# A change to a kernel

A Trainium2 kernel in raw Bass. Each change is traced through the code before it is run; then its result is given, and at the end why.

## The inputs

The reference program's inputs, by name, type and shape:

~~~text
x: float32 [2, 512, 128]
cond_1024: float32 [2, 128]
L0_cond_weight: float32 [128, 128]
L0_attn_w_qkv: float32 [384, 128]
L0_attn_w_out: float32 [128, 128]
L0_cond2_W_router: float32 [8, 256]
L0_cond2_router_bias: float32 [8]
L0_cond2_s_w1: float32 [2, 256, 128]
L0_cond2_s_w3: float32 [2, 256, 128]
L0_cond2_s_w2: float32 [2, 128, 256]
L0_cond2_r_w1: float32 [8, 128, 128]
L0_cond2_r_w2: float32 [8, 128, 128]
L0_ffn_W1: float32 [128, 32]
L0_ffn_b1: float32 [32]
L0_ffn_W2: float32 [32, 8]
L0_ffn_b2: float32 [8]
L0_ffn_Wa: float32 [8, 128, 512]
L0_ffn_Wb: float32 [8, 512, 128]
~~~

## The kernel

This version passes the check below. Parts that the changes do not touch are left out, as marked.

~~~python
import numpy as np
from contextlib import ExitStack
import concourse.bass as bass
from concourse import mybir
ALU = mybir.AluOpType
ACT = mybir.ActivationFunctionType
AX = mybir.AxisListType
F32 = mybir.dt.float32
F32R = mybir.dt.float32r
BF16 = mybir.dt.bfloat16
U32 = mybir.dt.uint32
P = 128
B, S, D = 2, 512, 128
NT = B * S
H, HD = 16, 8
HG = 4
NG = H // HG
GROUPS = B * NG
KB = S // P
# ... lines 20 to 26 left out
BANK = 512
EXPERTS, SHARED, HID_S, HID_R = 8, 2, 256, 128
ZONES, TOPZ, DFF, RH = 8, 3, 512, 32
SPREAD_UNITS = [[(j, qb, i * 2 * P) for i, qb in enumerate(blocks)] for blocks in ((0, 1), (2,), (3,)) for j in range(HG)]
PAIRED_UNITS = [[(2 * h2 + i, 1, i * 2 * P) for i in range(2)] for h2 in range(2)]
PAIRED_UNITS += [[(j, qb, 0)] for qb in (2, 3) for j in range(HG)] + [[(j, 0, j * P) for j in range(HG)]]
MX_UNITS = [SPREAD_UNITS if n < 2 else PAIRED_UNITS for n in range(GROUPS)]
MX_LIST = [(n, u) for n in range(GROUPS) for u in range(len(MX_UNITS[n]))]
RING_BANKS = (0, 1, 7)
SH_UNITS = SHARED * HID_S // P
EXP_UNITS = SH_UNITS + EXPERTS
ZM = DFF // P
FFN_UNITS = TOPZ * ZM
E_TOTAL = B * EXP_UNITS
UNITS = [u for b in range(B) for u in
         [("shared", b, i) for i in range(SH_UNITS)] + [("routed", b, e) for e in range(EXPERTS)]] + \
        [("zone", b, i) for b in range(B) for i in range(FFN_UNITS)]
N_UNITS = len(UNITS)
# ... lines 45 to 51 stand in the diff
def units_to(n, u=0):
    return sum(len(x) for x in MX_UNITS[:n]) + u
# ... lines 54 to 65 stand in the diff
    "invert last": [2],
    "normalise last": [4],
    "residual 1": [6],
    "gates 1": [10, 12, 12, 12],
    "x2 low": [15, 29],
    "choose zones": [17, 30],
    "weigh zones": [19, 31],
    "spread weights": [21, 33],
    "copy gates": [0, 14],
    "x1 high 1": [7],
    "exp 1": [10],
    "finish experts": [15, 26],
    "router tanh": [17, 28],
    "a high": [19, 20, 21, 31, 34, 37],
    "transpose gates": [2, 15],
    "turn sums": [2],
# ... lines 82 to 105 left out
EARLY = (NG - 1) * HG * HD
# ... lines 107 to 110 left out
def program(nc, io, scratch, out):
    ctx = ExitStack()
    with ctx:
        def sb(name, shape, dt=F32):
            return ctx.enter_context(nc.sbuf_tensor("t_" + name, shape, dt))
        def sem(name):
            return ctx.enter_context(nc.semaphore(name))
        psum = ctx.enter_context(nc.psum_tensor("psum", [P, 8, BANK], F32))
        ST, PV, QM = psum[:, 2:6, :], psum[:, 6, :], psum[:, 7, :]
        OUT, MISC = psum[:, 7, :], psum[:, 6, :]
        cond = sb("cond", [P, B])
        ys = sb("ys", [P, B])
        ys_sq = sb("ys_sq", [P, B])
        dvar = sb("dvar", [P, B])
        dexp = sb("dexp", [P, B])
        dinv = sb("dinv", [P, B])
        xT = sb("xT", [P, NT])
        small = sb("small", [P, W_END])
# ... lines 129 to 134 stand in the diff
        stacked = sb("stacked", [P, 2 * GROUPS, S], F32R)
        v_all = sb("v_all", [P, (GROUPS * KB * HG + 1) * VC])
        q_pad = [sb(f"q_pad{s}", [P, HG, S], F32R) for s in range(2)]
        k_two = [sb(f"k_pad{s}", [P, HG, S], F32R) for s in range(2)]
        row_max = [sb(f"row_max{s}", [P, KB, HG]) for s in range(2)]
        max_pad = [sb(f"max_pad{s}", [P, KB, P], BF16) for s in range(2)]
        probs = [sb(f"probs{s}", [P, 3, HG, BANK]) for s in range(2)]
        o_sb = [sb(f"o_sb{s}", [P, S]) for s in range(2)]
        packed_out = sb("packed_out", [P, S])
        packed_sum = sb("packed_sum", [P, S])
        sums = sb("sums", [P, B, S // HD])
        x1 = sb("x1", [P, NT])
        raw = sb("raw", [P, UP_COLS + DN_COLS])
        up_hi = sb("up_hi", [P, UP_COLS], F32R)
        up_lo = sb("up_lo", [P, UP_COLS], F32R)
        dn_hi = sb("dn_hi", [P, DN_COLS], F32R)
# ... lines 151 to 154 left out
        max_rows = [m[:, :, TOP:ROWS].rearrange("p k (j t) -> p k j t", t=2) for m in max_pad]
        p0 = probs[0][:].rearrange("p c j k -> p (c j k)")
        p1 = probs[1][:].rearrange("p c j k -> p (c j) k")
        consts, pattern, w_cond_sq = p0[:, 0:C_END], p0[:, 11 * BANK:12 * BANK], p1[:, 10, 0:D]
# ... lines 159 to 164 left out
        xc = raw[:, at:at + B * S].rearrange("p (b t) -> p b t", b=B)
# ... lines 166 to 180 left out
        gate_of = [f32_of(stacked[:, 2 * NG + e, :]) for e in range(EXPERTS)]
# ... lines 182 to 222 left out
        names = """
            ld_cond ld_xa ld_xb ld_x1 ld_wq ld_wk ld_wv ld_rota ld_rotb ld_sel ld_const ld_head ld_small ld_zones
            pads_early ys_ready sq_ready dsum_ready dinv_ready mod_ready exp_set dvar_ready cond_ready
            qk_ready v_ready v_copied rope_ready roped_ready hi_ready lo_ready sel_zero sel_ready causal_zero q1_zero k2_zero pads_zero ones_out q_last_ready q0_placed pj_copied v_ones
            const_ready rep_ready rep_copied mx_full mx_reduced mhi_ready m_ready qm_full qm_copied st_full
# ... lines 228 to 234 left out
        (ld_cond, ld_xa, ld_xb, ld_x1, ld_wq, ld_wk, ld_wv, ld_rota, ld_rotb, ld_sel, ld_const, ld_head, ld_small, ld_zones,
         pads_early, ys_ready, sq_ready, dsum_ready, dinv_ready, mod_ready, exp_set, dvar_ready, cond_ready,
         qk_ready, v_ready, v_copied, rope_ready, roped_ready, hi_ready, lo_ready, sel_zero, sel_ready, causal_zero, q1_zero, k2_zero, pads_zero, ones_out, q_last_ready, q0_placed, pj_copied,
         v_ones, const_ready, rep_ready, rep_copied, mx_full, mx_reduced, mhi_ready, m_ready, qm_full, qm_copied,
# ... lines 239 to 252 left out
        xc_ready = [sem(f"xc_ready{k}") for k in range(3)]
# ... lines 254 to 257 left out
        def up_cols(kind, i):
            if kind == "shared":
# ... lines 260 to 262 left out
        def dn_col(kind, i):
            return i * D if kind == "shared" else (SH_UNITS + i) * D
        chunks = [(up_hi, up_lo, c, c) for c in range(0, UP_COLS, S)] + \
                 [(dn_hi, dn_lo, c, UP_COLS + c) for c in range(0, DN_COLS, S)]
        def pair_of(i):
            r = i % RING
            return psum[:, 2 * r:2 * r + 2, :]
        def first_cond(h):
            return psum[:, 1 if h else 6, 0:S2]
        def first_turn(i, h):
            return psum[:, 2 + 2 * h + i, :].rearrange("p (t c) -> p t c", t=2)
        def first_stack(i, h):
            return psum[:, ((6, 7), (4, 5))[h][i], 0:S2]
# ... lines 276 to 290 left out
        def spill(queue, first, last, i, done):
            b = first // NG
            q = slice(32 * (first - b * NG), 32 * (last - b * NG))
# ... lines 294 to 304 left out
        def qm_bank(n):
            return ST[:, slot_of("exp", n - 1, STU - 1) + 1, :] if n else ring("lay", 0)
        def ring(*item):
            return psum[:, RING_BANKS[RING_ORDER.index(item) % len(RING_BANKS)], :]
        @block.sync
        def _(sp):
# ... lines 311 to 316 left out
            sp.dma_start(xT[:, cols(1)], io["xT"][:, cols(1)]).then_inc(ld_x1, 16)
            sp.dma_start(consts, io["consts"]).then_inc(ld_const, 16)
            sp.dma_start(head_mask[:], io["head"]).then_inc(ld_head, 16)
            sp.wait_ge(causal_zero, 1)
            sp.dma_start(causal[:, S - P:S], io["consts"][:, C_MASK:C_HEAD]).then_inc(ld_const, 16)
            def pad_q(n):
                s = n % 2
                if n >= 2:
                    sp.wait_ge(mx_full, units_to(n - 1) if n < 4 else units_to(n - 1) - 1)
                for j in range(HG):
                    q = head_rows(j)
                    sp.dma_start(f32_of(q_pad[s][q, j, :]), laid(n, 0)[q, :]).then_inc(q_padded[s], 16)
            def pad_k(n, pairs=(0, 1)):
                s = n % BUFS
                if n >= BUFS:
# ... lines 332 to 338 stand in the diff
                        sp.dma_start(f32_of(k_pad[s][q, j, 0:3 * P]), src).then_inc(k_padded[s][h2], 16)
            def set_ones(s):
                sp.dma_start(f32_of(k_pad[s][TOP:ROWS, :, :]), ones_dram.rearrange("(r j) t -> r j t", j=HG)
                             ).then_inc(ones_rows[s], 16)
            def load_k(n):
                sp.dma_start(f32_of(stacked[0:TOP, n, :]), laid(n, 1)).then_inc(ld_stack[n][1], 16)
            def load_q(n):
                if n >= BUFS:
                    sp.wait_ge(st_full, (n - 2) * STU)
                sp.dma_start(f32_of(q_mov[n % BUFS][0:TOP, :]), laid(n, 0)).then_inc(ld_stack[n][0], 16)
            def store_sums(n):
                sp.wait_ge(pv_copied, n + 1)
                sp.dma_start(scratch[n], o_sb[n % 2][:]).then_inc(stored[n % 2], 16)
            def load_experts(k):
                c = slice(k * S, (k + 1) * S)
# ... lines 354 to 357 left out
            def gather(b):
                n = NG * (b + 1) - b
                for s in range(2):
                    sp.wait_ge(stored[s], 16 * ((n + 1 - s) // 2))
                heads = scratch[b * NG:n].rearrange("g (j r) t -> (g j) r t", j=HG)
# ... lines 363 to 396 left out
            spill(sp, 2, NG, 0, spilled)
# ... lines 398 to 408 left out
            for n in range(GROUPS):
# ... lines 410 to 415 left out
                if n == 0:
                    spill(sp, NG, GROUPS, 0, spilled)
# ... lines 418 to 420 left out
                if n == 0:
                    spill(sp, NG, GROUPS, 1, spilled)
                if n == NG:
# ... lines 424 to 429 left out
                if n == NG - 1:
# ... lines 431 to 442 left out
            store_gates(0)
            spread_inverse(1)
            load_gates(0)
            sp.wait_ge(pv_full, GROUPS)
            for lo in range(0, ZONES, 4):
                sp.dma_start(zone_a[:, lo:lo + 4, :],
                             io["L0_ffn_Wa"][lo:lo + 4].rearrange("e p f -> p e f")).then_inc(ld_zones, 16)
                sp.dma_start(zone_b[:, lo:lo + 4, :].rearrange("p e (m d) -> p e m d", m=ZM),
                             io["L0_ffn_Wb"][lo:lo + 4].rearrange("e (m p) d -> p e m d", p=P)).then_inc(ld_zones, 16)
            store_gates(1)
            load_gates(1)
            for b in range(B):
                sp.wait_ge(y_ready, b + 1)
                sp.dma_start(out[:, cols(b)], y[:, b, :]).then_inc(stored_y, 16)
            sp.wait_ge(stored_y, 16 * B)
# ... lines 458 to 467 stand in the diff
            pool.wait_ge(dvar_ready, 1)
            G.tensor_tensor(dinv[:], dvar[:], dexp[:], ALU.pow).then_inc(dinv_ready, 1)
            G.memset(f32_of(k_pad[0][0:TOP]), 0.0).then_inc(pads_zero, 1)
            pool.wait_ge(lo_ready, 4)
            G.memset(v_all[:], 1.0).then_inc(v_ones, 1)
            G.memset(f32_of(k_pad[1][0:TOP]), 0.0).then_inc(pads_zero, 1)
            G.memset(max_pad[1][:], 0.0).then_inc(pads_early, 1)
            G.memset(ones_row[:], 1.0)
            G.memset(euler[:], float(np.e)).then_inc(euler_ready, 1)
            def split_low(k):
                hi, lo, c, at_ = chunks[k]
                pool.wait_ge(w_hi, k + 1)
                if k == UP_COLS // S:
                    for written in spilled:
                        pool.wait_ge(written, 2 * 16 * SPILLS)
                G.tensor_tensor(lo[:, c:c + S], raw[:, at_:at_ + S], f32_of(hi[:, c:c + S]),
                                ALU.subtract).then_inc(w_lo, 1)
            def turn(i):
                pool.wait_ge(pj_copied, i + 1)
                if i == 0:
                    pool.wait_ge(m_ready, 1)
                for t, o in enumerate((rope_c[i], rope_s[i])):
                    G.tensor_tensor(o.rearrange("p (h c) -> p h c", h=2),
                                    unrot[:, 2 * i + t, :].rearrange("p (h c) -> p h c", h=2),
                                    turns[:, :, t, :], ALU.mult).then_inc(rope_ready, 1)
            def turned(i):
                pool.wait_ge(rope_ready, 4 + 2 * i + 2)
                G.tensor_tensor(roped[:, i, :], rope_c[i], rope_s[i], ALU.add).then_inc(roped_ready, 1)
            def place_max(n):
                s = n % 2
                pool.wait_ge(mx_reduced, units_to(n + 1))
# ... lines 499 to 505 stand in the diff
                                ALU.subtract).then_inc(m_ready, 1)
            def spread_last_queries(n):
                pool.wait_ge(qm_copied, n + 1)
                if n == 0:
                    pool.wait_ge(ld_head, 16)
                    pool.wait_ge(rep_copied, 4)
                else:
                    pool.wait_ge(st_full, STU * n)
                    pool.wait_ge(ld_stack[n][0], 16)
                G.tensor_tensor(q_last[0:ROWS], f32_of(q_mov[n % BUFS][0:ROWS, 3 * P:S]).unsqueeze(1).broadcast_to([ROWS, HG, P]),
                                head_mask[0:ROWS].unsqueeze(2).broadcast_to([ROWS, HG, P]),
                                ALU.mult).then_inc(q_last_ready, 1)
            turn(0)
            turned(0)
            for n in range(GROUPS):
                for c in range(3):
# ... lines 522 to 524 left out
                    for o in ((0,) if c < 2 else (0, 2 * P)):
                        tri = probs[n % 2][:, c, :, o:o + P]
                        last = G.affine_select(out=tri, in_=tri, compare_op=ALU.is_ge, fill=0.0, base=0,
# ... lines 528 to 536 left out
                    if n == 0 and c:
# ... lines 538 to 541 left out
                        G.tensor_tensor(qk_lo[:, c - 1, :], roped[:, c - 1, :], f32_of(qk_hi[:, c - 1, :]),
# ... lines 543 to 545 left out
            for i in LO_POOL:
                if i == EXP_UNITS:
                    pool.wait_ge(x1_hi_ready, B)
                    G.tensor_tensor(x1_lo[:, 1, :], x1[:, cols(1)], f32_of(x1_hi[:, 1, :]),
# ... lines 550 to 555 left out
                G.tensor_tensor(h_lo[i % SLOTS], hidden[i % RING], f32_of(h_hi[i % SLOTS]),
                                ALU.subtract).then_inc(lo_done, 1)
            for b in range(B):
                pool.wait_ge(x1_ready, b + 1)
                pool.wait_ge(x2_ready, b + 1)
                G.tensor_tensor(x12[:, b, :], x1[:, cols(b)], x2[:, b, :], ALU.add).then_inc(x12_ready, 1)
# ... lines 562 to 564 left out
                G.tensor_tensor(zexp[:, b, :], euler[0:1, 0, 0:TOPZ], zdiff[:, b, :], ALU.pow).then_inc(z_exp, 1)
                for k in range(TOPZ):
                    z = b * TOPZ + k
                    w = zone_w[z % ZSLOTS]
                    zone = G.value_load(zidx[0:1, b, k:k + 1], min_val=0, max_val=ZONES - 1)
                    pool.wait_ge(a_hi, z + 1)
                    G.tensor_tensor(w[:, 1, :], zone_a[:, bass.ds(zone, 1), :], f32_of(w[:, 0, :]),
                                    ALU.subtract).then_inc(a_lo, 1)
                    G.tensor_copy(w[:, 2, :], zone_b[:, bass.ds(zone, 1), :]).then_inc(b_hi, 1)
                    pool.wait_ge(b_hi, z + 1)
                    G.tensor_tensor(w[:, 3, :], zone_b[:, bass.ds(zone, 1), :], f32_of(w[:, 2, :]),
                                    ALU.subtract).then_inc(b_lo, 1)
        @block.vector
        def _(dve):
# ... lines 579 to 591 left out
            V.tensor_scalar(xc[:, 0, 0:S2], first_cond(0), dinv[:, 0:1], None, ALU.mult).then_inc(xc_ready[0], 1)
# ... lines 593 to 602 left out
            def take_low(i, h):
                dve.wait_ge(hi_ready, 2 * h + i + 1)
                V.tensor_tensor(qk_lo[:, i, half(h)], roped[:, i, half(h)], f32_of(qk_hi[:, i, half(h)]),
                                ALU.subtract).then_inc(lo_ready, 1)
            def reduce_max(n, u):
                s = n % 2
                if u == 0 and n >= 2:
                    dve.wait_ge(m_ready, n - 1)
                dve.wait_ge(mx_full, units_to(n, u + 1))
                for j, qb, o in MX_UNITS[n][u]:
                    width = P * (qb + 1)
                    scores = ring("max", n, u)[:, o:o + width]
                    last = V.tensor_tensor_reduce(scores, scores,
                                                  causal[:, S - width:S], 1.0, 3 * BIG, ALU.add, ALU.max,
                                                  row_max[s][:, qb, j:j + 1])
                last.then_inc(mx_reduced, 1)
# ... lines 619 to 625 stand in the diff
                                ALU.subtract).then_inc(m_ready, 1)
            def invert(b):
                rows = EARLY if b else P
                dve.wait_ge(ld_sums, 16 * (b + 1))
                V.reciprocal(sums[0:rows, b, :], sums[0:rows, b, :]).then_inc(inv_ready, 1)
            def normalise(b):
                rows = EARLY if b else P
                dve.wait_ge(packed, 32 * (b + 1))
                V.tensor_tensor(packed_out[0:rows, :], packed_out[0:rows, :], packed_sum[0:rows, :],
                                ALU.mult).then_inc(onorm_ready, 1)
            def invert_last():
                dve.wait_ge(sums_turned, 1)
                V.reciprocal(inv_few[:], MISC[:, 0:KB * HG]).then_inc(few_ready, 1)
                dve.wait_ge(few_ready, 1)
                V.tensor_copy(inv_last[:], inv_few[:].rearrange("p (t j) -> p t j", t=KB).unsqueeze(3).broadcast_to(
                    [P, KB, HG, 32])).then_inc(last_inv, 1)
# ... lines 642 to 644 left out
            def residual(b):
                dve.wait_ge(proj_ready, b + 1)
                bank = ring("out", 0) if b == 0 else MISC
                V.tensor_tensor(x1[:, cols(b)], bank, xT[:, cols(b)], ALU.add).then_inc(x1_ready, 1)
            def take_outputs(n):
                dve.wait_ge(pv_full, n + 1)
                dve.wait_ge(stored[n % 2], 16 * (n // 2))
                V.tensor_copy(o_sb[n % 2][:], PV).then_inc(pv_copied, 1)
# ... lines 653 to 664 left out
            def gates(b, part):
# ... lines 666 to 675 left out
                elif part == 1:
# ... lines 677 to 685 left out
                elif part == 2:
# ... lines 687 to 722 left out
            def finish_hidden(i):
                kind, b, w = UNITS[i]
                r = i % RING
                if kind == "zone":
# ... lines 727 to 732 left out
                if kind == "shared":
# ... lines 734 to 778 left out
            for n, u in MX_LIST:
                reduce_max(n, u)
                if (n, u + 1) == (0, len(MX_UNITS[0])):
# ... lines 782 to 827 left out
        def _(act):
# ... lines 829 to 851 left out
            def place_q0(j, h):
# ... lines 853 to 855 left out
                A.activation(q_pad[0][0:TOP, j, half(h)], first_stack(0, h)[0:TOP, :], ACT.Identity,
                             scale=consts[0:TOP, C_HEAD + j:C_HEAD + j + 1]).then_inc(q0_placed, 1)
            def copy_k0(h):
                act.wait_ge(rep_ready, 2 * h + 2)
                A.copy(stacked[0:TOP, 0, half(h)], first_stack(1, h)[0:TOP, :]).then_inc(rep_copied, 1)
            def copy_q0(h):
                act.wait_ge(rep_ready, 2 * h + 1)
                A.copy(q_mov[0][0:TOP, half(h)], first_stack(0, h)[0:TOP, :]).then_inc(rep_copied, 1)
            def modulated(b, o, bank):
                act.wait_ge(cond_ready, 2 + b)
                act.wait_ge(dinv_ready, 1)
                A.activation(o, bank, ACT.Identity, scale=dinv[:, b:b + 1]).then_inc(xc_ready[1 + b], 1)
            def copy_v(b):
                act.wait_ge(v_ready, b + 1)
                if b == 0:
                    act.wait_ge(v_ones, 1)
# ... lines 872 to 878 stand in the diff
                at_ = slot_of("project", i)
                A.copy(unrot[:, 2 * i:2 * i + 2, :], ST[:, at_:at_ + 2, :]).then_inc(pj_copied, 1)
            def exp(n, u):
                s = n % 2
                c, h2 = divmod(u, 2)
                act.wait_ge(st_full, STU * n + u + 1)
                if n >= 2 and u == 0:
                    act.wait_ge(pv_full, n - 1)
                if n == 1 and u == 4:
                    act.wait_ge(roped_ready, 6)
                at_ = slot_of("exp", n, u)
                if c < 2:
                    w = S - c * P
                    o, scores = probs[s][:, c, 2 * h2:2 * h2 + 2, 0:w], ST[:, at_:at_ + 2, 0:w]
                elif h2 == 0:
# ... lines 894 to 902 left out
            def copy_pv(n):
# ... lines 904 to 906 left out
                A.copy(o_sb[n % 2][:], PV).then_inc(pv_copied, 1)
# ... lines 908 to 910 left out
            def activate(i):
                kind, b, w = UNITS[i]
# ... lines 913 to 916 left out
                if i >= RING:
                    if kind == "zone" or (kind == "routed" and i - RING not in LO_POOL):
# ... lines 919 to 921 left out
                if kind == "shared":
                    func, scale = ACT.Tanh, 0.5
                elif kind == "routed":
# ... lines 925 to 927 left out
                o = act_out[r] if kind == "shared" else hidden_of(i)
# ... lines 929 to 944 left out
            def gates_t_copy(b):
                act.wait_ge(gateT_full, b + 1)
                act.wait_ge(stored[0], 16 * (GROUPS // 2))
                A.copy(gate_rows[b], psum[0:KB * EXPERTS, 7 - b, 0:P]).then_inc(gateT_copied, 1)
# ... lines 949 to 969 left out
            def exp_of_minus_logits(b):
                act.wait_ge(logits, b + 1)
                bank = (ring("route", 0) if b == 0 else MISC)[:, 0:KB * EXPERTS]
                A.activation(e_neg[b], bank.rearrange("p (t e) -> p t e", t=KB), ACT.Exp,
                             scale=-1.0).then_inc(expneg, 1)
            def split_high(k):
                hi, lo, c, at_ = chunks[k]
                act.wait_ge(ld_raw[k], 16)
                if k == UP_COLS // S:
                    for written in spilled:
                        act.wait_ge(written, 2 * 16 * SPILLS)
                A.copy(hi[:, c:c + S], raw[:, at_:at_ + S]).then_inc(w_hi, 1)
            modulated(0, xc[:, 0, half(1)], first_cond(1))
            take_sel()
            take_hi_half(0, 0)
            take_hi_half(1, 0)
            modulated(1, xc[:, 1, :], psum[:, 2, :])
            place_q0(0, 0)
            copy_k0(0)
            take_hi_half(0, 1)
            place_q0(1, 0)
# ... lines 991 to 1005 stand in the diff
            for n in range(GROUPS):
                exp(n, 0)
                if n == 1:
                    take_hi(1)
                exp(n, 1)
                if 0 < n < GROUPS - 1:
                    copy_pv(n - 1)
                exp(n, 2)
                if (n, 0) in SPLITS:
                    split_high(SPLITS[n, 0])
                exp(n, 3)
                exp(n, 4)
                if n == 0:
# ... lines 1019 to 1026 stand in the diff
                if (n, 2) in SPLITS:
                    split_high(SPLITS[n, 2])
            activate(0)
            copy_pv(GROUPS - 1)
            gates_t_copy(0)
            hidden_hi(0)
            for i in range(1, N_UNITS):
                activate(i)
                for b in due("finish experts", i):
                    finish_experts(b)
                for b in due("copy gates", i):
                    gates_t_copy(b)
                if UNITS[i][0] != "zone":
                    if i > 1:
                        hidden_hi(i - 1)
                else:
                    if UNITS[i - 1][0] != "zone":
                        hidden_hi(i - 1)
                    hidden_hi(i)
                for _ in due("x1 high 1", i):
                    x1_high(1)
                for _ in due("exp 1", i):
                    exp_of_minus_logits(1)
                for b in due("router tanh", i):
                    router_tanh(b)
                for z in due("a high", i):
                    zone_a_high(z)
        @block.tensor
# ... lines 1055 to 1064 stand in the diff
            T.matmul(QM[:, 0:B], w_cond_sq, ys_sq[:], start=True, stop=True).then_inc(dsum_ready, 1)
            def modulate_half(h):
                pe.wait_ge(mod_ready, 1)
                pe.wait_ge(ld_xb if h else ld_xa, 16)
                T.matmul(first_cond(h), w_mod[:, 0, :], xT[:, h * S2:(h + 1) * S2],
                         start=True, stop=True).then_inc(cond_ready, 1)
            def modulate():
                pe.wait_ge(mod_ready, 2)
                pe.wait_ge(ld_x1, 16)
                pe.wait_ge(rope_ready, 1)
                T.matmul(psum[:, 2, :], w_mod[:, 1, :], xT[:, cols(1)], start=True, stop=True).then_inc(cond_ready, 1)
            def wait_slot(*item):
                k = ST_ORDER.index(item)
                if k < 2:
                    pe.wait_ge(q0_placed, 2 * HG)
                    pe.wait_ge(rep_copied, 4)
                    return
                kind, n, *u = ST_ORDER[k - 2]
                if kind == "exp":
                    pe.wait_ge(exp_done, STU * n + u[0] + 1)
                else:
                    pe.wait_ge(pj_copied, n + 1)
            def wait_ring(*item):
                k = RING_ORDER.index(item)
                if k < len(RING_BANKS):
                    if k == 1:
                        pe.wait_ge(xc_ready[1], 1)
                    elif k == 2:
                        pe.wait_ge(rep_copied, 1)
                    return
# ... lines 1095 to 1102 stand in the diff
                pe.wait_ge(xc_ready[h], 1)
                pe.wait_ge(ld_wk if i else ld_wq, 16)
                for t in range(2):
                    last = T.matmul(first_turn(i, h)[:, t, :], w_qk[:, i, t, :],
                                    xc[:, 0, h * S2:(h + 1) * S2], start=True, stop=True)
                last.then_inc(qk_ready, 1)
            def project(i):
                pe.wait_ge(xc_ready[2], 1)
                if i == 0:
                    pe.wait_ge(rope_ready, 2)
                    at_ = 0
                else:
                    wait_slot("project", i)
                    at_ = slot_of("project", i)
                for t in range(2):
                    last = T.matmul(ST[:, at_ + t, :], w_qk[:, i, t, :], xc[:, 1, :], start=True, stop=True)
                last.then_inc(qk_ready, 1)
# ... lines 1120 to 1130 stand in the diff
                pe.wait_ge(sel_ready, 1)
                pe.wait_ge(lo_ready, 2 * h + i + 1)
                if h == 0:
                    pe.wait_ge(xc_ready[0], 1)
                    pe.wait_ge(dinv_ready, 1)
                else:
                    pe.wait_ge(rope_ready, i + 1)
                bank = first_stack(i, h)
                half = slice(h * S2, (h + 1) * S2)
                T.matmul(bank, sel[:, 0, 2 * i, :], qk_hi[:, i, half], start=True, stop=False)
                T.matmul(bank, sel[:, 0, 2 * i + 1, :], qk_lo[:, i, half], start=False, stop=True).then_inc(rep_ready, 1)
            def scores_for_max(n, u):
                s = n % 2
                pieces = MX_UNITS[n][u]
                if n == 0:
# ... lines 1146 to 1157 stand in the diff
                        pe.wait_ge(padded, 32 * (n // BUFS + 1))
                    last = T.matmul(bank.rearrange("p (j k) -> p j k", j=HG), q_mov[n % BUFS][0:TOP, 0:P],
                                    k_pad[n % BUFS][0:TOP, :, 0:P], start=True, stop=True)
                else:
                    for j, qb, o in pieces:
                        width = max(2 * P, P * (qb + 1))
                        last = T.matmul(bank[:, o:o + width], q_pad[s][0:TOP, j, qb * P:(qb + 1) * P],
                                        stacked[0:TOP, n, 0:width], start=True, stop=True)
                last.then_inc(mx_full, 1)
            def lay_max_under_q(n):
                pe.wait_ge(m_ready, n + 1)
                if n:
                    wait_slot("exp", n - 1, STU - 1)
                else:
                    wait_ring("lay", 0)
                if n == 0:
                    pe.wait_ge(const_ready, 1)
                for qb in range(KB):
                    last = T.matmul(qm_bank(n)[:, qb * P:(qb + 1) * P], max_pad[n % 2][:, qb, :], minus_ident_b[:],
                                    start=True, stop=True)
                last.then_inc(qm_full, 1)
            def scores_for_exp(n, u):
                s = n % BUFS
                c, h2 = divmod(u, 2)
                if u == 0:
                    pe.wait_ge(qm_copied, n + 1)
                    if n == 0:
                        pe.wait_ge(rep_copied, 4)
# ... lines 1186 to 1194 left out
                if c < 2:
                    for i in range(2):
                        k = k_pad[s][0:ROWS, 2 * h2 + i, c * P:(c + 1) * P]
                        last = T.matmul(ST[:, at_ + i, 0:S - c * P], k, q[:, c * P:S], start=True, stop=True)
                elif h2 == 0:
                    for j in range(HG):
                        o = j % 2 * 2 * P
                        last = T.matmul(ST[:, at_ + j // 2, o:o + 2 * P], k_pad[s][0:ROWS, j, 2 * P:3 * P], q[:, 2 * P:S],
                                        start=True, stop=True)
                else:
                    pe.wait_ge(q1_zero, 2)
                    pe.wait_ge(q_last_ready, n + 1)
                    last = T.matmul(ST[:, at_, :].rearrange("p (j q) -> p j q", j=HG), stacked[0:ROWS, n, 3 * P:S],
                                    q_last[0:ROWS], start=True, stop=True)
                last.then_inc(st_full, 1)
            def weigh_v(n, kb, lo, hi):
# ... lines 1211 to 1221 stand in the diff
                    last = T.matmul(PV[32 * j:32 * j + 32, lo:hi], v_all[:, v0:v0 + 32],
                                    probs[n % 2][:, c, j, o:o + hi - lo], start=(kb == 0 and lo == 0),
                                    stop=(kb == KB - 1), skip_group_check=True)
                if kb == KB - 1:
                    last.then_inc(pv_full, 1)
            modulate_half(0)
            modulate_half(1)
            for h in range(2):
                project_half(0, h)
                project_half(1, h)
            modulate()
            keep_warm(FILL[0])
            stack_half(0, 0)
            stack_half(1, 0)
            project(0)
            scores_for_max(0, 0)
            stack_half(0, 1)
            stack_half(1, 1)
            for u in range(1, len(MX_UNITS[0])):
# ... lines 1241 to 1246 stand in the diff
            lay_max_under_q(0)
            for u in range(2, FIRST):
                scores_for_max(1, u)
            def project_out(b):
                pe.wait_ge(onorm_ready, b + 1)
                pe.wait_ge(ld_small, 16)
                if b == 0:
                    wait_ring("out", 0)
                    T.matmul(ring("out", 0), small[:, W_OUT:W_OUT + D], packed_out[:],
                             start=True, stop=True).then_inc(proj_ready, 1)
                else:
                    pe.wait_ge(last_norm, 1)
                    T.matmul(MISC, small[0:EARLY, W_OUT:W_OUT + D], packed_out[0:EARLY, :], start=True, stop=False)
                    T.matmul(MISC, small[:, W_LAST:W_LAST + D], o_sb[1][:], start=False,
                             stop=True).then_inc(proj_ready, 1)
            def turn_sums():
                pe.wait_ge(pv_copied, GROUPS)
                for t in range(KB):
                    last = T.matmul(MISC[:, t * HG:(t + 1) * HG], o_sb[1][:, t * P:(t + 1) * P],
                                    small[:, W_SPREAD:W_SPREAD + HG], start=True, stop=True)
                last.then_inc(sums_turned, 1)
            def spread_sums():
                pe.wait_ge(last_inv, 1)
                for t in range(KB):
                    last = T.matmul(MISC[:, t * P:(t + 1) * P], inv_last[:, t, :, :].rearrange("p j r -> p (j r)"),
                                    f32_of(ident_r[:]), start=True, stop=True)
                last.then_inc(spread_full, 1)
            def route_experts(b):
# ... lines 1275 to 1278 left out
                bank = ring("route", 0) if b == 0 else MISC
                T.matmul(bank[:, 0:KB * EXPERTS], temb[:, b, :], small[:, W_RT:W_RB], start=True, stop=True)
                for t in range(KB):
                    last = T.matmul(bank[:, t * EXPERTS:(t + 1) * EXPERTS],
# ... lines 1283 to 1285 left out
            def three(o, hi, lo, x_hi, x_lo, start, stop):
                T.matmul(o, hi, x_hi, start=start, stop=False)
                T.matmul(o, lo, x_hi, start=False, stop=False)
                return T.matmul(o, hi, x_lo, start=False, stop=stop)
            def up(i):
                kind, b, w = UNITS[i]
# ... lines 1292 to 1295 left out
                elif i < RING:
                    pe.wait_ge(exp_done, GROUPS * STU)
                elif UNITS[i - RING][0] == "shared":
# ... lines 1299 to 1307 left out
                if kind == "zone":
# ... lines 1309 to 1316 left out
                else:
                    if w == 0 and kind == "shared":
                        pe.wait_ge(x1_lo_ready, b + 1)
                    for t, c in enumerate(up_cols(kind, w)):
# ... lines 1321 to 1325 left out
            def down(i):
                kind, b, w = UNITS[i]
                r = i % RING
                pe.wait_ge(lo_done, i + 1)
                first = w == 0 and kind != "routed"
                final = i + 1 == N_UNITS or (UNITS[i + 1][2] == 0 and UNITS[i + 1][0] != "routed")
                if first:
                    if i == 0:
                        pe.wait_ge(gateT_copied, 1)
                    elif kind == "shared":
                        pe.wait_ge(x2_ready, b)
                    elif b == 0:
# ... lines 1338 to 1340 left out
                if kind == "zone":
# ... lines 1342 to 1346 left out
                else:
                    c = dn_col(kind, w)
                    hi, lo = dn_hi[:, c:c + D], dn_lo[:, c:c + D]
                three(sum_of(i), hi, lo, h_hi[i % SLOTS], h_lo[i % SLOTS], first, final).then_inc(down_done, 1)
            def transpose_gates(b):
# ... lines 1352 to 1355 left out
                last = T.transpose(psum[0:KB * EXPERTS, 7 - b, 0:P], gate[:, b].rearrange("p e t -> p (e t)"), f32_of(ident_r[:]))
                last.then_inc(gateT_full, 1)
            def zone_hidden(b):
# ... lines 1359 to 1363 left out
                T.matmul(MISC[0:RH, 64:65], small[:, W_Z1:W_Z1 + RH], pooled[:, b:b + 1],
                         start=True, stop=True).then_inc(z_hid, 1)
            def zone_logits(b):
                pe.wait_ge(z_tanh, b + 1)
                T.matmul(MISC[0:1, 72:80], hid[:, b:b + 1], small[0:RH, W_Z2:W_Z2 + ZONES],
                         start=True, stop=True).then_inc(z_logit, 1)
            def zone_spread(b):
                pe.wait_ge(z_w, b + 1)
                T.matmul(MISC[:, 80:80 + TOPZ], ones_row[:], zw[:, b, :], start=True, stop=True).then_inc(z_bc, 1)
            for n in range(GROUPS):
                def maximum(i):
                    for unit in max_units(n, i):
# ... lines 1376 to 1382 left out
                    weigh_v(n - 1, 1, P, S)
                    weigh_v(n - 1, 2, 2 * P, S)
                    weigh_v(n - 1, 3, 3 * P, S)
                maximum(3)
                scores_for_exp(n, 2)
                if n == GROUPS - 1:
                    project_out(0)
                scores_for_exp(n, 3)
                maximum(4)
                maximum(5)
                maximum(6)
                scores_for_exp(n, 4)
                if n == GROUPS - 1:
                    route_experts(0)
                weigh_v(n, 0, 0, S)
# ... lines 1398 to 1405 stand in the diff
                maximum(10)
            up(0)
            weigh_v(GROUPS - 1, 1, P, S)
            weigh_v(GROUPS - 1, 2, 2 * P, S)
            weigh_v(GROUPS - 1, 3, 3 * P, S)
            for i in range(1, N_UNITS + LAG):
                for b in due("transpose gates", i):
                    transpose_gates(b)
                for _ in due("turn sums", i):
                    turn_sums()
                for _ in due("spread sums", i):
                    spread_sums()
                for _ in due("project 1", i):
                    project_out(1)
                for _ in due("route 1", i):
# ... lines 1421 to 1431 left out
def host_constants():
# ... lines 1433 to 1442 left out
    consts[:, C_MASK:C_HEAD] = np.where(k > q, np.float32(BIG), np.float32(0.0)).T
# ... lines 1444 to 1447 left out
    cos = np.cos(ang).astype(np.float32).T
    sin = np.sin(ang).astype(np.float32).T
# ... lines 1450 to 1455 left out
def laid_out(inputs):
# ... lines 1457 to 1462 left out
    small[:, W_OUT:W_OUT + D] = a["L0_attn_w_out"].T
# ... lines 1464 to 1467 left out
    small[:, W_R:W_R + EXPERTS] = wr[:, 0:D].T
    small[:, W_RT:W_RB] = np.tile(wr[:, D:2 * D].T, (1, KB))
# ... lines 1470 to 1482 left out
    arrays = {
        "xT": a["x"].reshape(NT, D).T, "condT": a["cond_1024"].T, "L0_cond_weight": a["L0_cond_weight"],
        "w_all": np.concatenate([wq[0:D], rot[0:D], wq[D:2 * D], rot[D:2 * D], wq[2 * D:]]).T,
# ... lines 1486 to 1491 left out
def kernel(**inputs):
# ... lines 1493 to 1496 left out
    io = {n: nc.dram_tensor("in_" + n, a.shape, F32, kind="ExternalInput").ap() for n, a in arrays.items()}
    scratch = nc.dram_tensor("scratch", (GROUPS + 1 + -(-(2 * (GROUPS - BY_PE) * TOP + 2 * HG * HG) // P), P, S), F32, kind="Internal").ap()
    out = nc.dram_tensor("out_0_dram", (D, NT), F32, kind="ExternalOutput").ap()
    program(nc, io, scratch, out)
    r = run_bass_kernel_spmd(nc, [{"in_" + n: a for n, a in arrays.items()}], core_ids=[0])
    return np.ascontiguousarray(r.results[0]["out_0_dram"].T).reshape(B, S, D)
~~~

## The check

Each version is built for the chip and then run in the instruction-level simulator with its race detector on. The run must end, and the outputs must be finite and agree with the reference within bounds. A version can fail by a data race, a semaphore race, a deadlock, NaN or inf, wrong values, a read of memory that it has not written, or a refusal by the build. The simulator fills memory that was never written with NaN and refuses most reads of bytes that still belong to an earlier tile.

## Change 1, to the kernel above

~~~diff
--- before.py
+++ after.py
@@ -45,7 +45,7 @@
 LEAD, FIRST = 7, 4
 BY_PE = 1
 SPILLS = 2
-SLICES, LAY_AT = 11, 8
+SLICES = 11
 ST_ORDER = [("project", 0), ("project", 1)]
 for _n in range(GROUPS):
     ST_ORDER += [("exp", _n, _u) for _u in range(STU)]
@@ -54,12 +54,10 @@
 def max_units(n, i):
     first, end = units_to(n + 1, LEAD if n else FIRST), units_to(n + 2, LEAD)
     return MX_LIST[first + (end - first) * i // SLICES:first + (end - first) * (i + 1) // SLICES]
-RING_ORDER = [("max", 0, _u) for _u in range(7)] + [("v", 0)] + [("max", 0, _u) for _u in range(7, len(MX_UNITS[0]))]
+RING_ORDER = [("max", 0, _u) for _u in range(len(MX_UNITS[0]))]
 RING_ORDER += [("max", 1, _u) for _u in range(2)] + [("lay", 0)] + [("max", 1, _u) for _u in range(2, FIRST)]
 for _n in range(GROUPS):
-    RING_ORDER += [("max", *_u) for _i in range(LAY_AT) for _u in max_units(_n, _i)]
-    RING_ORDER += [("v", 1)] if _n == 0 else []
-    RING_ORDER += [("max", *_u) for _i in range(LAY_AT, SLICES) for _u in max_units(_n, _i)]
+    RING_ORDER += [("max", *_u) for _i in range(SLICES) for _u in max_units(_n, _i)]
 RING_ORDER += [("out", 0), ("route", 0)]
 AT = {
     "normalise 1": [3],
@@ -129,6 +127,7 @@
         head_mask = sb("head_mask", [P, HG])
         sel = sb("sel", [P, NG, 4, P], F32R)
         ident_r = sb("ident_r", [P, P], F32R)
+        warm = sb("warm", [P, BANK], BF16)
         minus_ident_b = sb("minus_ident_b", [P, P], BF16)
         causal = sb("causal", [P, S])
         q_two = sb("q_two", [P, 2, S], F32R)
@@ -332,7 +331,7 @@
                     sp.wait_ge(st_full, (n - 2) * STU)
                 for h2 in pairs:
                     if n < BY_PE:
-                        sp.wait_ge(rep_copied, 2)
+                        sp.wait_ge(rep_copied, 3)
                     for j in (2 * h2, 2 * h2 + 1):
                         q = head_rows(j)
                         src = f32_of(stacked[q, n, 0:3 * P]) if n < BY_PE else laid(n, 1)[q, 0:3 * P]
@@ -458,10 +457,11 @@
         @block.gpsimd
         def _(pool):
             G = nc.gpsimd
-            G.memset(max_pad[0][:], 0.0).then_inc(pads_early, 1)
+            G.memset(warm[:], 0.0).then_inc(pads_early, 1)
             G.memset(f32_of(sel[:, 0, :, :]), 0.0).then_inc(sel_zero, 1)
             G.memset(dexp[:], -0.5).then_inc(exp_set, 1)
             G.memset(causal[:, 0:S - P], 0.0).then_inc(causal_zero, 1)
+            G.memset(max_pad[0][:], 0.0).then_inc(pads_early, 1)
             pool.wait_ge(ld_cond, 32)
             G.tensor_tensor(w_cond_sq, w_cond, w_cond, ALU.mult).then_inc(sq_ready, 1)
             pool.wait_ge(exp_set, 1)
@@ -499,7 +499,7 @@
                 if n >= 2:
                     pool.wait_ge(qm_full, n - 1)
                 else:
-                    pool.wait_ge(pads_early, n + 1)
+                    pool.wait_ge(pads_early, n + 2)
                 G.tensor_copy(max_rows[s][:, :, :, 0], row_max[s][:]).then_inc(mhi_ready, 1)
                 pool.wait_ge(mhi_ready, n + 1)
                 G.tensor_tensor(max_rows[s][:, :, :, 1], row_max[s][:], max_rows[s][:, :, :, 0],
@@ -619,7 +619,7 @@
             def place_first_max():
                 s, n = 0, 0
                 dve.wait_ge(mx_reduced, units_to(1))
-                dve.wait_ge(pads_early, 1)
+                dve.wait_ge(pads_early, 2)
                 V.tensor_copy(max_rows[s][:, :, :, 0], row_max[s][:]).then_inc(mhi_ready, 1)
                 dve.wait_ge(mhi_ready, n + 1)
                 V.tensor_tensor(max_rows[s][:, :, :, 1], row_max[s][:], max_rows[s][:, :, :, 0],
@@ -872,7 +872,7 @@
                 v_cols = v_all[:, 0:GROUPS * KB * HG * VC].rearrange("p (n k j c) -> p n k j c", n=GROUPS, k=KB, j=HG)
                 for kb in range(KB):
                     A.copy(v_cols[:, b * NG:(b + 1) * NG, kb, :, 0:HD],
-                           ring("v", b)[:, kb * P:(kb + 1) * P].rearrange("p (g j d) -> p g j d", g=NG, j=HG)
+                           PV[:, kb * P:(kb + 1) * P].rearrange("p (g j d) -> p g j d", g=NG, j=HG)
                            ).then_inc(v_copied, 1)
             def copy_projection(i):
                 act.wait_ge(qk_ready, 4 + i + 1)
@@ -991,15 +991,16 @@
             take_hi_half(1, 1)
             place_q0(2, 0)
             place_q0(3, 0)
+            copy_q0(0)
             copy_k0(1)
             for j in range(HG):
                 place_q0(j, 1)
             A.activation(minus_ident_b[:], consts[:, C_ID:C_MASK], ACT.Identity, scale=-1.0)
             A.copy(ident_r[:], consts[:, C_ID:C_MASK]).then_inc(const_ready, 1)
             copy_projection(0)
-            copy_q0(0)
             copy_q0(1)
             copy_v(0)
+            copy_v(1)
             spill(act, 2, NG, 1, spilled)
             copy_projection(1)
             copy_qm(0)
@@ -1019,8 +1020,6 @@
                     take_hi(0)
                 if n + 1 < GROUPS:
                     copy_qm(n + 1)
-                if n == 0:
-                    copy_v(1)
                 if n == GROUPS - 1:
                     exp_of_minus_logits(0)
                 exp(n, 5)
@@ -1055,10 +1054,9 @@
         def _(pe):
             T = nc.tensor
             pe.wait_ge(pads_early, 1)
-            warm = max_pad[0][:].rearrange("p a b -> p (a b)")
-            def keep_warm(times):
+            def keep_warm(times, bank=psum[:, 0, :]):
                 for _ in range(times):
-                    T.matmul(psum[:, 0, :], warm[:, 0:P], warm, start=True, stop=True)
+                    T.matmul(bank, warm[:, 0:P], warm[:], start=True, stop=True)
             keep_warm(WARM)
             pe.wait_ge(ys_ready, 2)
             pe.wait_ge(sq_ready, 1)
@@ -1095,8 +1093,6 @@
                 kind, n, *u = RING_ORDER[k - len(RING_BANKS)]
                 if kind == "max":
                     pe.wait_ge(mx_reduced, units_to(n, u[0] + 1))
-                elif kind == "v":
-                    pe.wait_ge(v_copied, KB * (n + 1))
                 else:
                     pe.wait_ge(qm_copied, n + 1)
             def project_half(i, h):
@@ -1120,11 +1116,14 @@
             def project_v(b):
                 if b == 0:
                     pe.wait_ge(xc_ready[0], 1)
+                    pe.wait_ge(q0_placed, HG)
+                    pe.wait_ge(rep_copied, 2)
+                else:
+                    pe.wait_ge(v_copied, KB)
                 pe.wait_ge(xc_ready[1 + b], 1)
                 pe.wait_ge(ld_wv, 16)
-                wait_ring("v", b)
                 for kb in range(KB):
-                    last = T.matmul(ring("v", b)[:, kb * P:(kb + 1) * P], xc[:, b, kb * P:(kb + 1) * P],
+                    last = T.matmul(PV[:, kb * P:(kb + 1) * P], xc[:, b, kb * P:(kb + 1) * P],
                                     w_v, start=True, stop=True)
                 last.then_inc(v_ready, 1)
             def stack_half(i, h):
@@ -1146,12 +1145,14 @@
                     if u < 2 * HG:
                         pe.wait_ge(q0_placed, u + 1)
                     if u in (0, HG):
-                        pe.wait_ge(rep_copied, 1 + u // HG)
+                        pe.wait_ge(rep_copied, 3 if u else 1)
                 elif u == 0:
                     pe.wait_ge(q_padded[s], 16 * HG * ((n + 1) // 2))
                     pe.wait_ge(ld_stack[n][1], 16)
                 wait_ring("max", n, u)
                 bank = ring("max", n, u)
+                if (n == 0 and u) or (n, u) in ((1, 0), (1, 1)):
+                    keep_warm(1, bank)
                 if len(pieces) == HG:
                     pe.wait_ge(ld_stack[n][0], 16)
                     for padded in k_padded[n % BUFS]:
@@ -1211,11 +1212,10 @@
                 c = min(kb, 2)
                 pe.wait_ge(masked, 3 * n + c + 1)
                 if kb == 0 and lo == 0:
-                    pe.wait_ge(v_copied, KB * (n // NG + 1))
                     if n:
                         pe.wait_ge(pv_copied, n)
                     else:
-                        pe.wait_ge(xc_ready[2], 1)
+                        pe.wait_ge(v_copied, KB * B)
                 o = lo - kb * P + (2 * P if kb == 3 else 0)
                 for j in range(HG):
                     v0 = ((n * KB + kb) * HG + j) * VC
@@ -1241,6 +1241,8 @@
                 scores_for_max(0, u)
                 if u == 6:
                     project_v(0)
+                if u == 9:
+                    project_v(1)
             project(1)
             scores_for_max(1, 0)
             scores_for_max(1, 1)
@@ -1398,8 +1400,6 @@
                 maximum(7)
                 if n + 1 < GROUPS:
                     lay_max_under_q(n + 1)
-                if n == 0:
-                    project_v(1)
                 maximum(8)
                 scores_for_exp(n, 5)
                 maximum(9)
~~~

### Trace

1. Hunks in order.
- Constants: `LAY_AT` goes, `SLICES = 11` stays.
- `RING_ORDER`: both `v` items leave, so later items change bank among 0, 1 and 7.
- SBUF: new `warm`, [128, 512] BF16, 1024 bytes per partition.
- `pad_k`: `rep_copied` threshold 2 becomes 3.
- Pool: `warm` is cleared first, `max_pad[0]` fourth; both increment `pads_early`.
- `place_max` waits for `n + 2`, `place_first_max` for 2.
- `copy_v` reads `PV` (bank 6).
- Scalar queue: `copy_q0(0)` moves before `copy_k0(1)`; `copy_v(1)` moves from the group loop to just after `copy_v(0)`.
- PE: `keep_warm` uses `warm` and takes a bank; `wait_ring` loses its `v` arm; `project_v` writes PV with new waits; `scores_for_max` gets a new threshold and a filler; `weigh_v` waits change; `project_v(1)` moves to after u = 9.

2. `pads_early`. The Pool increments are warm = 1, `max_pad[0]` = 2, `max_pad[1]` = 3. The PE's first wait is 1, and its filler reads only `warm`. `place_first_max` waits for 2, and `place_max(1)` waits for 1 + 2 = 3. For n >= 2 the wait is `qm_full`. The Trainium skill warns that Pool cores do not wait for each other between instructions, but these memsets have disjoint targets and the consumers wait on completion counts. The count is consistent.

3. The filler operands. `warm[:, 0:P]` is 128 columns and `warm[:]` is 512 moving columns, both bf16. The output is one 2 KiB fp32 bank. The old local `warm` is removed, so the closure resolves to the new tensor. The instruction is legal.

4. `rep_copied`. The scalar engine now runs `copy_k0(0)` = 1, `copy_q0(0)` = 2, `copy_k0(1)` = 3, `copy_q0(1)` = 4. `pad_k(0)` reads `stacked[q, 0, 0:384]`, which spans both K halves, and waits for 3. Scores u = 0 reads columns 0:256 and waits for 1. At u = 4 the width is 384 and the wait is `3 if u else 1`, so 3. The visible full waits for 4 still mean all four copies. Each threshold matches.

5. Bank 6 before `project_v(0)`. Its earlier users are `first_cond(0)` and `first_stack(0, 0)`. The first is read by the Vector instruction that raises `xc_ready[0]`, which `stack_half(0, 0)` and `project_v(0)` both await. The second is read by `place_q0(0..3, 0)` and `copy_q0(0)`. In the scalar queue the four half-0 placements precede every half-1 placement, so `q0_placed >= HG` means exactly those. `rep_copied >= 2` now means `copy_q0(0)` finished. Under the old copy order 2 would have meant `copy_k0(1)`; the reorder supplies the right meaning.

6. Bank 6 between the V projections. `project_v(0)` gives `v_ready` = 1; four copies give `v_copied` = 4; `project_v(1)` waits `v_copied >= KB` = 4; its last matmul gives `v_ready` = 2; four more copies give 8. The first `weigh_v(0, 0, 0, S)` waits `KB * B` = 8, so PV is free and both halves of `v_all` are filled. Is the removed `xc_ready[2]` wait needed? `project_v(1)` waits `xc_ready[1 + b]`, which is `xc_ready[2]`, earlier on the PE. Later groups wait `pv_copied >= n`, after that same PE wait for 8.

7. Is there a cycle at u = 9? The scalar queue reaches `copy_v(0)` after `copy_projection(0)` and `copy_q0(1)`. Those need `project(0)` and both `stack_half(..., 1)`, all issued before u = 1. `copy_v(0)` also needs `v_ones`, which the Pool raises after `lo_ready >= 4`; the `take_low` work feeding it needs high halves made earlier in the scalar queue. `copy_v(1)` then blocks the queue until the PE passes scores 7, 8 and 9. Those need `q0_placed >= 8`, already issued, and reductions 5, 6 and 7 from the Vector engine. No printed one of these depends on a scalar instruction after `copy_v(1)`. `project(1)` follows on the PE and needs `q0_placed` 8 and `rep_copied` 4, both raised before the V copies. No cycle appears.

8. The new ring. Max (0, 0) to (0, 11) have k = 0 to 11. (1, 0) is 12 on bank 0, (1, 1) is 13 on bank 1, and `lay` is 14 on bank 7. Lay waits for item 11, `mx_reduced >= 12`. (1, 2) and (1, 3) are 15 and 16. Item 17 is the first of the group loop, on bank 7, and waits `qm_copied >= 1`. PE issue order agrees: `scores_for_max(1, 0)`, `(1, 1)`, lay, then 2 and 3.

9. The ring's first trips. k = 0 is bank 0, used earlier only by fillers on the same queue. k = 1 is bank 1, guarded by `xc_ready[1]` against the scalar read of `first_cond(1)`. k = 2 is bank 7, guarded by `rep_copied >= 1` against `copy_k0(0)`. The older QM sum there feeds `dinv_ready`, which `stack_half` awaits.

10. The filler inside `scores_for_max`. It stands after `wait_ring`, so for k = 3 (u = 3, bank 0) `mx_reduced >= 1` has freed the bank. In a middle trip, (1, 0) at k = 12 waits for 10 reductions. The score matmul follows on the same queue with `start=True`; the Trainium skill says matmuls complete in program order. `mx_full` rises only on the real matmul, so zeros cannot reach the reduction.

11. The ring's end. There are 12 * 2 + 11 * 6 = 90 max items plus lay, so `out` is k = 91 on bank 1 and `route` is k = 92 on bank 7; they were on banks 0 and 1. `out` waits for item 88, `mx_reduced >= 88`; item 89 precedes route on bank 7. All 90 reductions precede `m_ready` = 8 and thus the PE's `lay_max_under_q(7)`.

12. Can route in bank 7 meet another user? `exp_of_minus_logits(0)` reads it through `ring("route", 0)`. `transpose_gates(0)` also writes bank 7, but with gates derived from those exponentials, and `down(0)` waits `gateT_copied`. `residual(0)` reads `ring("out", 0)` by name. If `pair_of(0)` takes banks 0 and 1, then `up(0)` consumes x1 produced by that read, and bank 0's final max is already reduced. The first waits in `up` and `route_experts` are among the left-out lines; the order along the printed data chain rests on waits that are partly left out.

13. Moving `copy_q0(0)` earlier writes half of `q_mov[0]` sooner. Its source has `rep_ready >= 1`. Aliases of `q_mov` are in left-out lines, so no conflict can be claimed. The last use of `xc` is still `project_v(1)` or `project(1)`; the guards on reloading `raw` are left out too.

14. Space grows by 1024 bytes. Several sizes (`UP_COLS`, `VC`, `W_END`, lines 151 to 154) are left out, so a total cannot be formed.

15. No fault survives. The riskiest access is `project_v(0)` overwriting bank 6 while the Q copies may still read it; `pe.wait_ge(q0_placed, HG)` and `pe.wait_ge(rep_copied, 2)` close it with the reordered copies. Residual risk lies in hidden aliases, hidden semaphore thresholds and the SBUF total. The forecast is a pass.

Verdict before the run: it passes the check (chance of passing: 83 in 100).

### Result

The version passed the check.

## Why change 1 passed

A near version failed with a data race:

~~~text
RaceCondition: Single-core race (core 0)
WRITE(t_max_pad0) without proper synchronization with prior op READ(t_max_pad0) which is PE instruction #71, but this WRITE is only synchronized with PE instructions through #65.
Prior Instruction I-2117 :  PE Matmult wait:S[mx_reduced]>=11 out=[dt.float32@psum_set+512:[[4096, 128], [1, 512]]] in=[dt.bfloat16@t_max_pad0_set:[[512, 128], [1, 512]], dt.bfloat16@t_max_pad0_set:[[512, 128], [1, 128]]] start_tensor_calc=True stop_tensor_calc=True tile_size=(128, 128) tile_position=(0, 0) 
[cut]
~~~

From that version to this one:

~~~diff
--- before.py
+++ after.py
@@ -128,4 +128,5 @@
         sel = sb("sel", [P, NG, 4, P], F32R)
         ident_r = sb("ident_r", [P, P], F32R)
+        warm = sb("warm", [P, BANK], BF16)
         minus_ident_b = sb("minus_ident_b", [P, P], BF16)
         causal = sb("causal", [P, S])
@@ -457,8 +458,9 @@
         def _(pool):
             G = nc.gpsimd
-            G.memset(max_pad[0][:], 0.0).then_inc(pads_early, 1)
+            G.memset(warm[:], 0.0).then_inc(pads_early, 1)
             G.memset(f32_of(sel[:, 0, :, :]), 0.0).then_inc(sel_zero, 1)
             G.memset(dexp[:], -0.5).then_inc(exp_set, 1)
             G.memset(causal[:, 0:S - P], 0.0).then_inc(causal_zero, 1)
+            G.memset(max_pad[0][:], 0.0).then_inc(pads_early, 1)
             pool.wait_ge(ld_cond, 32)
             G.tensor_tensor(w_cond_sq, w_cond, w_cond, ALU.mult).then_inc(sq_ready, 1)
@@ -498,5 +500,5 @@
                     pool.wait_ge(qm_full, n - 1)
                 else:
-                    pool.wait_ge(pads_early, n + 1)
+                    pool.wait_ge(pads_early, n + 2)
                 G.tensor_copy(max_rows[s][:, :, :, 0], row_max[s][:]).then_inc(mhi_ready, 1)
                 pool.wait_ge(mhi_ready, n + 1)
@@ -618,5 +620,5 @@
                 s, n = 0, 0
                 dve.wait_ge(mx_reduced, units_to(1))
-                dve.wait_ge(pads_early, 1)
+                dve.wait_ge(pads_early, 2)
                 V.tensor_copy(max_rows[s][:, :, :, 0], row_max[s][:]).then_inc(mhi_ready, 1)
                 dve.wait_ge(mhi_ready, n + 1)
@@ -1053,8 +1055,7 @@
             T = nc.tensor
             pe.wait_ge(pads_early, 1)
-            warm = max_pad[0][:].rearrange("p a b -> p (a b)")
             def keep_warm(times, bank=psum[:, 0, :]):
                 for _ in range(times):
-                    T.matmul(bank, warm[:, 0:P], warm, start=True, stop=True)
+                    T.matmul(bank, warm[:, 0:P], warm[:], start=True, stop=True)
             keep_warm(WARM)
             pe.wait_ge(ys_ready, 2)
~~~

The easiest break was the filler added before scores (1, 0) and (1, 1). `place_first_max` writes `max_pad[0]` after `dve.wait_ge(mx_reduced, units_to(1))`, a count of 12. That covers PE work only through the score matmul of (0, 11).

In the near version `warm` was a view of `max_pad[0]`. The message names a matmul with `mx_reduced>=11`, output at element 512 (bank 1) and operands in `t_max_pad0`. That is the filler for (1, 1): ring item 13 waits for item 10.

From the last matmul of (0, 11), `project(1)` issues two, then (1, 0) a filler and two scores, then comes this filler. The sixth after #65 is #71, as printed. The write is likely the first copy of `place_first_max`, since the cut message names only its tensor.

Here `warm = sb("warm", [P, BANK], BF16)` is cleared once, the PE waits `pads_early` 1, and nothing printed writes it again, so no later write can meet a filler's read. The earlier kernel shared the buffer safely: its printed fillers, all before the first scores, were issued ahead of the matmuls whose `mx_full` the Vector engine awaits. The deciding rule, that a write needs an ordering after earlier reads, comes from the message.

On a chip. No chip run of this version is shown, and a pass in the simulator leaves that open.

The trace in hindsight. The forecast was right. Step 2 came nearest, with "The PE's first wait is 1, and its filler reads only `warm`", but it never asked what a later write to `max_pad[0]` would do. Step 10 checked only the filler's output bank and its order with the score matmul, not its operands, and step 15 named bank 6 as riskiest, while the near run failed on the filler's operand. One detail of step 1 is false: `max_pad[0]` is now cleared by the fifth Pool memset, not the fourth, which changes none of the counts in step 2. The recount agrees: 12 units in groups 0 and 1, 11 in six others, 90 in all; `out` is item 91 and `route` item 92; `mx_reduced` thresholds 10 for (1, 0) and 88 for `out`. Steps 12, 13 and 14 rested on left-out lines; the pass settles, for the simulator, their doubts about bank reuse, hidden aliases, the reload of `raw` and space.

To carry over. When filler matmuls are added at later points, check every later write to the buffer they read against the semaphore value its writer waits for, not only the bank they write. A score count met before the filler is issued does not cover the filler's read.
